# A change to a kernel

A Trainium2 kernel in Tile. Each change is traced through the code before it is run; then its result is given, and at the end why.

## The inputs

From the reference program:

~~~python
kernel_name = 'mk_gnn_resnorm_d1_gnn_r8_62d724'
~~~

The reference program's inputs, by name, type and shape:

~~~text
x: float32 [8192, 256]
src: int32 [131072]
dst: int32 [131072]
edge_attr_64: float32 [131072, 64]
L0_gnn_w_e: float32 [64, 256]
L0_gnn_b_e: float32 [256]
L0_gnn_w1: float32 [256, 256]
L0_gnn_b1: float32 [256]
L0_gnn_w2: float32 [256, 256]
L0_gnn_b2: float32 [256]
L0_gnn_bn1_g: float32 [256]
L0_gnn_bn1_b: float32 [256]
L0_gnn_in_w: float32 [768, 256]
L0_gnn_in_b: float32 [768]
L0_gnn_out_w: float32 [256, 256]
L0_gnn_out_b: float32 [256]
L0_gnn_bn2_g: float32 [256]
L0_gnn_bn2_b: float32 [256]
L0_gnn_m_w1: float32 [256, 512]
L0_gnn_m_b1: float32 [512]
L0_gnn_m_w2: float32 [512, 256]
L0_gnn_m_b2: float32 [256]
L0_gnn_bn3_g: float32 [256]
L0_gnn_bn3_b: float32 [256]
~~~

## The kernel

This version passes the check below.

~~~python
from contextlib import ExitStack
import concourse.bass as bass
import concourse.tile as tile
from concourse import mybir
from concourse.bass import ds
from concourse.masks import make_identity
from concourse._compat import with_exitstack
FP = mybir.dt.float32
I32 = mybir.dt.int32
AF = mybir.ActivationFunctionType
ALU = mybir.AluOpType
AX = mybir.AxisListType
PSUM = bass.MemoryType.PSUM
DRAM = bass.MemoryType.DRAM
PE = mybir.EngineType.PE
P = 128
N, C, E, ED, H, NPG = 8192, 256, 131072, 64, 4, 32
DH = C // H
KC = C // P
BE = 1024
NB = E // BE
NH = 4
WN = P // NH
TJ = BE // NH // P
TB = NH * TJ
QR = 32
EQ = P // QR
NPB = N // NB
WB = 160
WL = 48
CH = 512
NCH = N // CH
BPC = NB // NCH
TN = CH // P
GT = P // NPG
NX = 20
ND = 2
NV = 26
TAIL = 104
SHARE = 0.42
AGG_ROWS = N + 2 * P
TE = 8
RS = 1.0 / (1.0 + 1e-5) ** 0.5
LN_EPS = 1e-5
REST = -1.0
PAUSE = -2.0
def slack(b):
    p = min(max(0.5, b / NB), (b + 1) / NB) if b < NB // 2 else max(min(0.5, (b + 1) / NB), b / NB)
    return min(WL, -8 * (-(2 + 2 * WL * (p * (1 - p)) ** 0.5) // 8))
SLACK = [int(slack(b)) for b in range(NB)]
def first_node(b):
    return b * NPB - SLACK[b]
def window(b):
    return NPB + 2 * SLACK[b]
VECS = ["b1", "b2", "bn1_g", "bn1_b", "in_b", "out_b", "bn2_g", "bn2_b", "m_b1", "m_b2", "bn3_g", "bn3_b"]
@with_exitstack
def gnn_kernel(ctx: ExitStack, tc: tile.TileContext, x, src, dst, edge_attr, w, out):
    nc = tc.nc
    const = ctx.enter_context(tc.tile_pool(name="const", bufs=1))
    dram = ctx.enter_context(tc.tile_pool(name="dram", bufs=1, space=DRAM))
    srcd = const.tile([P, ND * NH, TJ], I32, name="srcd")
    for b in range(ND):
        for m in range(EQ):
            (nc.sync, nc.scalar)[m % 2].dma_start(
                srcd[m * QR : (m + 1) * QR, b * NH : (b + 1) * NH, :],
                src[b * BE : (b + 1) * BE].rearrange("(g j r m) -> m r g j", j=TJ, r=QR, m=EQ)[m],
            )
    ident = const.tile([P, P], FP, name="ident")
    make_identity(nc, ident)
    iota_n = const.tile([P, WB], FP, name="iota_n")
    nc.gpsimd.iota(iota_n, pattern=[[1, WB]], base=0, channel_multiplier=0, allow_small_or_imprecise_dtypes=True)
    iota_p = const.tile([P, 1], FP, name="iota_p")
    nc.gpsimd.iota(iota_p, pattern=[[0, 1]], base=0, channel_multiplier=1, allow_small_or_imprecise_dtypes=True)
    eps_t = const.tile([P, 1], FP, name="eps_t")
    nc.vector.memset(eps_t, LN_EPS)
    sel = const.tile([P, P], FP, name="sel")
    nc.vector.memset(sel, 0.0)
    for h in range(2):
        nc.vector.memset(sel[h * ED : h * ED + 1, :], 1.0)
    xb = dram.tile([N, C], FP, name="xb")
    agg = dram.tile([AGG_ROWS, C], FP, name="agg")
    srci = const.tile([P, NB, TB], I32, name="srci")
    rel = const.tile([P, NB, TB], FP, name="rel")
    wrow = const.tile([P, NB], FP, name="wrow")
    width = const.tile([1, 1], I32, name="width")
    we = const.tile([P, C], FP, name="we")
    be = const.tile([P, C], FP, name="be")
    w1 = const.tile([P, KC, C], FP, name="w1")
    w2 = const.tile([P, KC, C], FP, name="w2")
    mw1 = const.tile([P, KC, 2 * C], FP, name="mw1")
    mw2 = const.tile([P, 2 * KC, C], FP, name="mw2")
    inT = const.tile([P, KC, 3 * C], FP, name="inT")
    outT = const.tile([P, KC, C], FP, name="outT")
    nrows = sum(w[v].shape[0] // P for v in VECS)
    vec = const.tile([P, nrows], FP, name="vec")
    col = {}
    r = 0
    for v in VECS:
        n = w[v].shape[0] // P
        col[v] = (r, n)
        r += n
    def v_(name, i=0, n=1):
        return vec[:, col[name][0] + i : col[name][0] + i + n]
    bd = const.tile([P, TN, H, GT, NPG], FP, name="bd")
    s1 = const.tile([P, KC], FP, name="s1")
    s2 = const.tile([P, KC], FP, name="s2")
    s3 = const.tile([P, KC], FP, name="s3")
    s12 = const.tile([P, KC], FP, name="s12")
    cA = const.tile([P, KC], FP, name="cA")
    c3 = const.tile([P, KC], FP, name="c3")
    fast = ExitStack()
    epool = fast.enter_context(tc.tile_pool(name="edge", bufs=1))
    npool = fast.enter_context(tc.tile_pool(name="node", bufs=1))
    pps = fast.enter_context(tc.tile_pool(name="fast_ps", bufs=1, space=PSUM))
    def bank():
        return pps.tile([P, CH], FP, name="at", tag="at", bufs=3)
    def bank2():
        return pps.tile([P, 2, CH], FP, name="pe", tag="pe", bufs=2)
    xs_of = {}
    def gather(b):
        xs = epool.tile([P, NH, TJ, C], FP, name="xs", tag="xs", bufs=4)
        for h in range(NH):
            for j in range(TJ):
                idx = srcd[:, b * NH + h, j : j + 1] if b < ND else srci[:, b, h * TJ + j : h * TJ + j + 1]
                nc.gpsimd.indirect_dma_start(
                    out=xs[:, h, j, :],
                    out_offset=None,
                    in_=x if b < NX else xb[:, :],
                    in_offset=bass.IndirectOffsetOnAxis(ap=idx, axis=0),
                )
        xs_of[b] = xs
    ea_of = {}
    def load_edges(b):
        ea = ea_of[b] = epool.tile([P, QR + NH * EQ * ED], FP, name="ea", tag="ea", bufs=2)
        for j in range(TJ):
            for i in range(ED // QR):
                p0, c0 = j * ED + i * QR, (1 - i) * QR
                nc.sync.dma_start(
                    ea[p0 : p0 + QR, c0 : c0 + NH * EQ * ED].rearrange("r (g d) -> r g d", g=NH),
                    edge_attr[b * BE : (b + 1) * BE, :].rearrange("(g j r m) d -> j r g (m d)", j=TJ, r=QR, m=EQ)[j],
                )
    gather(0)
    gather(1)
    eaT_of, spots = {}, []
    def between():
        for do in spots:
            do()
    def edge_transpose(b):
        ea = ea_of.pop(b)
        eaT = eaT_of[b] = epool.tile([P, NH * EQ, QR], FP, name="eaT", tag="eaT", bufs=2)
        nc.vector.transpose(eaT, ea[:, QR:].rearrange("p (g d) -> p g d", d=ED)[:, :, :QR])
    pe_of, msg_of, oh_of, pw_of, newest = {}, {}, {}, {}, {}
    def edge_products(b, pairs=range(0, NH, 2)):
        eaT = eaT_of[b].rearrange("p (h m) r -> p h (m r)", h=NH)
        for h in pairs:
            pe = bank2().rearrange("p i (u c) -> p i u c", u=2)
            half = [slice(i * ED, (i + 1) * ED) for i in range(2)]
            if b < NX:
                for i, rows in enumerate(half):
                    nc.tensor.matmul(
                        pe[:, i], sel[rows, :], be[rows, None, :].to_broadcast([ED, 2, C]), start=True, stop=False, skip_group_check=True
                    )
            for u in range(2):
                for i, rows in enumerate(half):
                    nc.tensor.matmul(
                        pe[:, i, u, :], eaT[rows, h + u], we[rows, :], start=(b >= NX), stop=True, skip_group_check=True
                    )
            pe_of[b, h] = pe
    def next_edges(b):
        if b < NB:
            edge_transpose(b)
        if b + 2 < NB:
            load_edges(b + 2)
    def edge_messages(b, pairs=range(0, NH, 2)):
        xs = xs_of[b]
        if b not in msg_of:
            msg_of[b] = epool.tile([P, NH, TJ, C], FP, name="msg", tag="msg", bufs=3)
        msg = msg_of[b]
        n = 2 if b < NB - 1 else 1
        for h in pairs:
            pe = pe_of.pop((b, h))
            for u in range(0, 2, n):
                hs = slice(h + u, h + u + n)
                for js in [slice(0, TJ)] if n == 2 or h + u < NH - 1 else [slice(j, j + 1) for j in range(TJ)]:
                    nc.vector.tensor_add(
                        msg[:, hs, js].rearrange("p u i c -> p i u c"), pe[:, js, u : u + n, :],
                        xs[:, hs, js].rearrange("p u i c -> p i u c"),
                    )
                    nc.scalar.activation(msg[:, hs, js], msg[:, hs, js], AF.Relu)
        between()
    def edge_hot(b):
        oh = oh_of[b] = epool.tile([P, TB, WN], FP, name="oh", tag="oh", bufs=2)
        for t0 in range(0, TB, TB // 2):
            ts = slice(t0, t0 + TB // 2)
            nc.vector.tensor_tensor(
                oh[:, ts],
                iota_n[:, None, :WN].to_broadcast([P, TB // 2, WN]),
                rel[:, b, ts, None].to_broadcast([P, TB // 2, WN]),
                ALU.is_equal,
            )
    def group_sums(pw, i, b, turns):
        for h, j in turns:
            nc.tensor.matmul(
                pw[h * WN : (h + 1) * WN, i, :], oh_of[b][:, h * TJ + j, :], msg_of[b][:, h, j, :],
                start=(j == 0), stop=(j == TJ - 1), skip_group_check=True,
            )
    def some_sums(b, groups):
        if b not in pw_of:
            pw_of[b] = pps.tile([P, 2, C], FP, name="pw", tag="pw", bufs=1)
        group_sums(pw_of[b], 0, b, [(h, j) for h in groups for j in range(TJ)])
    def edge_sums(blocks):
        n = len(blocks)
        pw = pw_of.pop(blocks[0], None)
        if pw is None:
            pw = pps.tile([P, 2, C], FP, name="pw", tag="pw", bufs=1)
            for i, b in enumerate(blocks):
                group_sums(pw, i, b, [(h, j) for j in range(TJ) for h in range(NH)])
        ws = epool.tile([P, 2, C], FP, name="ws", tag="ws", bufs=2)
        newest["ws"] = nc.scalar.copy(ws[:, :n], pw[:, :n]).ins
        oh2 = epool.tile([P, 2, WB], FP, name="oh2", tag="oh2")
        for i, b in enumerate(blocks):
            wn = window(b)
            nc.vector.tensor_scalar(oh2[:, i, :wn], iota_n[:, :wn], wrow[:, b : b + 1], None, ALU.is_equal)
        return blocks, ws, oh2
    def edge_place(blocks, ws, oh2):
        l2 = pps.tile([P, KC, C], FP, name="l2", tag="pw", bufs=1)
        last = len(blocks) - 1
        n = first_node(blocks[0])
        for i, b in enumerate(blocks):
            at, wn = first_node(b) - n, window(b)
            for k in range(KC):
                nc.tensor.matmul(
                    l2[:, k, at : at + wn], ws[:, i, k * P : (k + 1) * P], oh2[:, i, :wn],
                    start=(i == 0 and k == 0), stop=(i == last), skip_group_check=True,
                )
        end = max(first_node(b) + window(b) for b in blocks)
        for c in range(max(n, 0) // CH, (min(end, N) - 1) // CH + 1):
            assert chunk[c]["v"]
            a, z = max(n, c * CH), min(end, (c + 1) * CH)
            xT = chunk[c]["xT"][:, :, a - c * CH : z - c * CH]
            newest["xT"] = nc.vector.tensor_add(xT, l2[:, :, a - n : z - n], xT).ins
    chunk = [{} for _ in range(NCH)]
    stated = [True]
    def load_nodes(n0, st, pool):
        xn = st["xn"] = pool.tile([P, TN, C], FP, name="xn", tag="xn", bufs=4)
        nc.sync.dma_start(xn, x[ds(n0, CH), :].rearrange("(t p) c -> p t c", p=P))
    with tc.tile_pool(name="setup", bufs=1) as sp:
        srci_r = npool.tile([P, BE], I32, name="srci_r", tag="y")
        nc.sync.dma_start(srci_r, src.rearrange("(s e) -> s e", s=NB))
        load_edges(0)
        dsti_r = npool.tile([P, BE], I32, name="dsti_r", tag="h1")
        for h in range(2):
            nc.sync.dma_start(we[h * ED : (h + 1) * ED, :], w["w_e"])
        load_edges(1)
        nc.sync.dma_start(be, w["b_e"][None, :].to_broadcast([P, C]))
        nc.sync.dma_start(dsti_r, dst.rearrange("(s e) -> s e", s=NB))
        in_r = npool.tile([P, 3 * KC, C], FP, name="in_r", tag="m1")
        out_r = npool.tile([P, KC, C], FP, name="out_r", tag="vn")
        vec_r = npool.tile([nrows, P], FP, name="vec_r", tag="pr")
        for v in VECS:
            r, n = col[v]
            nc.sync.dma_start(vec_r[r : r + n, :], w[v].rearrange("(r p) -> r p", p=P))
        nc.sync.dma_start(in_r, w["in_w"].rearrange("(o p) c -> p o c", p=P))
        load_nodes(0, chunk[0], npool)
        nc.sync.dma_start(out_r, w["out_w"].rearrange("(o p) c -> p o c", p=P))
        load_nodes(CH, chunk[1], npool)
        srcf = npool.tile([P, NH * TJ, EQ, QR], FP, name="srcf", tag="zT")
        nc.vector.tensor_copy(srcf, srci_r.rearrange("s (t r m) -> s t m r", r=QR, m=EQ))
        for h in range(NH):
            ps = bank()[:, : TJ * NB].rearrange("p (j s) -> p j s", j=TJ)
            for j in range(TJ):
                nc.tensor.transpose(ps[:, j, :], srcf[:, h * TJ + j].rearrange("s m r -> s (m r)"), ident)
            nc.vector.tensor_copy(srci[:, :, h * TJ : (h + 1) * TJ].rearrange("p s j -> p j s"), ps)
        for b in range(2):
            edge_transpose(b)
            load_edges(b + 2)
        edge_products(0)
        next_edges(2)
        edge_messages(0)
        nc.vector.memset(bd, 0.0)
        def turned(rows, cols, no):
            for o in range(no):
                ps = bank()[:, : KC * P].rearrange("p (k n) -> p k n", k=KC)
                for k in range(KC):
                    nc.tensor.transpose(ps[:, k, :], rows[:, o, k * P : (k + 1) * P], ident)
                nc.scalar.copy(cols[:, :, o * P : (o + 1) * P], ps)
        turned(in_r, inT, 3 * KC)
        ps = bank()[:, :nrows]
        nc.tensor.transpose(ps, vec_r, ident[:nrows, :nrows])
        nc.vector.tensor_copy(vec, ps)
        for s, g in ((s1, "bn1_g"), (s2, "bn2_g"), (s3, "bn3_g")):
            nc.vector.tensor_scalar(s, v_(g, 0, KC), RS, None, ALU.mult)
        nc.vector.tensor_add(s12, s1, s2)
        t1 = sp.tile([P, KC], FP, name="t1")
        t2 = sp.tile([P, KC], FP, name="t2")
        nc.vector.tensor_mul(t1, s1, v_("b2", 0, KC))
        nc.vector.tensor_mul(t2, s2, v_("out_b", 0, KC))
        nc.vector.tensor_add(t1, t1, v_("bn1_b", 0, KC))
        nc.vector.tensor_add(t2, t2, v_("bn2_b", 0, KC))
        nc.vector.tensor_add(cA, t1, t2)
        t3 = sp.tile([P, KC], FP, name="t3")
        nc.vector.tensor_mul(t3, s3, v_("m_b2", 0, KC))
        nc.vector.tensor_add(c3, t3, v_("bn3_b", 0, KC))
        turned(out_r, outT, KC)
        dstf = npool.tile([P, NH * TJ, EQ, QR], FP, name="dstf", tag="oT")
        nc.vector.tensor_copy(dstf, dsti_r.rearrange("s (t r m) -> s t m r", r=QR, m=EQ))
        dst3 = dstf.rearrange("s (h j) m r -> s h (j m r)", j=TJ)
        lo = sp.tile([P, NH], FP, name="lo")
        hi = sp.tile([P, NH], FP, name="hi")
        nc.vector.tensor_reduce(lo, dst3, AX.X, ALU.min)
        nc.vector.tensor_reduce(hi, dst3, AX.X, ALU.max)
        for h in range(NH):
            nc.vector.tensor_scalar(dst3[:, h], dst3[:, h], lo[:, h : h + 1], None, ALU.subtract)
        for h in range(NH):
            ps = bank()[:, : TJ * NB].rearrange("p (j s) -> p j s", j=TJ)
            for j in range(TJ):
                nc.tensor.transpose(ps[:, j, :], dstf[:, h * TJ + j].rearrange("s m r -> s (m r)"), ident)
            nc.vector.tensor_copy(rel[:, :, h * TJ : (h + 1) * TJ].rearrange("p s j -> p j s"), ps)
        base = sp.tile([P, 1], FP, name="base")
        top = sp.tile([P, 1], FP, name="top")
        wide_by = sp.tile([P, 1], FP, name="wide_by")
        ups = [b for b in range(1, NB) if SLACK[b] != SLACK[b - 1]]
        assert all(abs(SLACK[b] - SLACK[b - 1]) == 8 for b in ups)
        fell = [b for b in ups if SLACK[b] < SLACK[b - 1]]
        nc.vector.tensor_scalar(wide_by, iota_p, float(ups[0]), None, ALU.is_ge)
        for b in ups[1:]:
            nc.vector.scalar_tensor_tensor(
                wide_by, iota_p, float(b), wide_by, op0=ALU.is_lt if b in fell else ALU.is_ge, op1=ALU.add
            )
        nc.vector.tensor_scalar(wide_by, wide_by, 8.0, float(SLACK[0] - 8 * len(fell)), ALU.mult, ALU.add)
        nc.vector.tensor_scalar(base, iota_p, float(NPB), wide_by, ALU.mult, ALU.subtract)
        nc.vector.tensor_scalar(top, iota_p, float(NPB), wide_by, ALU.mult, ALU.add)
        over = sp.tile([P, 3, NH], FP, name="over")
        nc.vector.tensor_sub(over[:, 0, :], hi, lo)
        nc.vector.tensor_scalar(over[:, 0, :], over[:, 0, :], float(WN - 1), None, ALU.subtract)
        nc.vector.tensor_scalar(lo, lo, base, None, ALU.subtract)
        nc.vector.tensor_scalar(over[:, 1, :], lo, -1.0, None, ALU.mult)
        nc.vector.tensor_scalar(over[:, 2, :], hi, top, float(NPB - 1), ALU.subtract, ALU.subtract)
        worst = sp.tile([P, 1], FP, name="worst")
        nc.vector.tensor_reduce(worst, over.rearrange("p a h -> p (a h)"), AX.X, ALU.max)
        lo2 = npool.tile([P, NH, WN], FP, name="lo2", tag="qk")
        nc.vector.tensor_copy(lo2, lo[:, :, None].to_broadcast([P, NH, WN]))
        iota_w = sp.tile([P, 1], FP, name="iota_w")
        nc.vector.tensor_copy(iota_w, iota_p)
        for h in range(1, NH):
            step = sp.tile([P, 1], FP, name="step", tag="step", bufs=2)
            nc.vector.tensor_scalar(step, iota_p, float(h * WN), float(-WN), ALU.is_ge, ALU.mult)
            nc.vector.tensor_add(iota_w, iota_w, step)
        ps = bank()[:, : 2 * NB].rearrange("p (i s) -> p i s", i=2)
        nc.tensor.transpose(ps[:, 0, :], lo2.rearrange("p h n -> p (h n)"), ident)
        nc.tensor.transpose(ps[:, 1, :], worst.to_broadcast([P, P]), ident)
        nc.vector.tensor_scalar(wrow, ps[:, 0, :], iota_w, None, ALU.add)
        widthf = sp.tile([1, 1], FP, name="widthf")
        nc.vector.tensor_reduce(widthf, ps[0:1, 1, :], AX.X, ALU.max)
        nc.vector.tensor_scalar(widthf, widthf, 0.0, None, ALU.max)
        nc.vector.tensor_copy(width, widthf)
    def attention_front(n0, st, pool, bank):
        if "xn" not in st:
            load_nodes(n0, st, pool)
            yield REST
        xn = st["xn"]
        xT = st["xT"] = pool.tile([P, KC, CH], FP, name="xT", tag="xT", bufs=4)
        hA = st["hA"] = pool.tile([P, KC, CH], FP, name="hA", tag="hA", bufs=4)
        for k in range(KC):
            ps = bank()
            for t in range(TN):
                nc.tensor.transpose(ps[:, t * P : (t + 1) * P], xn[:, t, k * P : (k + 1) * P], ident)
            nc.scalar.copy(xT[:, k, :], ps)
            nc.scalar.activation(
                hA[:, k, :], xT[:, k, :], AF.Identity, scale=s12[:, k : k + 1], bias=cA[:, k : k + 1]
            )
        yield 0.9
        qk = st["qk"] = pool.tile([P, 2 * KC, CH], FP, name="qk", tag="qk")
        for o in range(2 * KC):
            ps = bank()
            for k in range(KC):
                nc.tensor.matmul(
                    ps, inT[:, k, o * P : (o + 1) * P], xT[:, k, :], start=(k == 0), stop=(k == KC - 1)
                )
            nc.scalar.activation(qk[:, o, :], ps, AF.Identity, bias=v_("in_b", o))
            st["front"] = o == 2 * KC - 1
            yield 1.7
    def attention_back(st, pool, bank, bank2):
        xT, hA, qk = st["xT"], st["hA"], st["qk"]
        vn = pool.tile([P, TN, C], FP, name="vn", tag="vn")
        for t0 in range(0, TN, 2):
            ps = bank()
            for t in range(t0, t0 + 2):
                for k in range(KC):
                    nc.tensor.matmul(
                        ps[:, (t - t0) * C : (t - t0 + 1) * C],
                        xT[:, k, t * P : (t + 1) * P],
                        inT[:, k, 2 * C :],
                        start=(k == 0),
                        stop=(k == KC - 1),
                    )
            nc.vector.tensor_copy(vn[:, t0 : t0 + 2, :].rearrange("p t c -> p (t c)"), ps)
            st["v"] = t0 + 2 == TN
            yield 1.7
        pr = pool.tile([P, TN, H, NPG], FP, name="pr", tag="pr")
        for hh in range(H // 2):
            two = bank2()
            for t in range(TN):
                for s in range(2):
                    a = t * P
                    nc.tensor.matmul(
                        two[:, s, a : a + P],
                        qk[s * DH : (s + 1) * DH, hh, a : a + P],
                        qk[s * DH : (s + 1) * DH, KC + hh, a : a + P],
                        start=True,
                        stop=True,
                    )
            two4 = two.rearrange("p s (t k) -> p s t k", t=TN)
            for g in range(GT):
                q = slice(g * NPG, (g + 1) * NPG)
                nc.scalar.copy(pr[q, :, 2 * hh : 2 * hh + 2, :].rearrange("p t s k -> p s t k"), two4[q, :, :, q])
        st["scores"] = True
        yield 1.8
        prf = pr.rearrange("p t h k -> p (t h k)")
        pr3 = pr.rearrange("p t h k -> p (t h) k")
        mx = pool.tile([P, TN * H], FP, name="mx", tag="mx")
        nc.vector.tensor_reduce(mx, pr3, AX.X, ALU.max)
        parts = [slice(a, a + H) for a in range(0, TN * H, H)]
        for q in parts:
            nc.vector.tensor_sub(pr3[:, q], pr3[:, q], mx[:, q, None].to_broadcast([P, H, NPG]))
        nc.scalar.activation(prf, prf, AF.Exp, scale=1.0 / DH**0.5)
        yield PAUSE if stated[0] else 0.0
        sm = pool.tile([P, TN * H], FP, name="sm", tag="sm")
        nc.vector.tensor_reduce(sm, pr3, AX.X, ALU.add)
        nc.vector.reciprocal(sm, sm)
        for q in parts:
            nc.vector.tensor_mul(pr3[:, q], pr3[:, q], sm[:, q, None].to_broadcast([P, H, NPG]))
        for g in range(GT):
            q = slice(g * NPG, (g + 1) * NPG)
            nc.vector.transpose(bd[q, :, :, g, :].rearrange("p t h q -> p (t h) q"), pr3[q])
        yield REST
        oT = pool.tile([P, KC, CH], FP, name="oT", tag="oT")
        for k in range(KC):
            ps = bank()
            for t in range(TN):
                for s in range(2):
                    h = 2 * k + s
                    nc.tensor.matmul(
                        ps[s * DH : (s + 1) * DH, t * P : (t + 1) * P],
                        vn[:, t, h * DH : (h + 1) * DH],
                        bd[:, t, h].rearrange("p g q -> p (g q)"),
                        start=True,
                        stop=True,
                    )
            nc.scalar.activation(oT[:, k, :], ps, AF.Identity, bias=v_("in_b", 2 * KC + k))
        yield 1.8
        for o in range(KC):
            ps = bank()
            for k in range(KC):
                nc.tensor.matmul(
                    ps, outT[:, k, o * P : (o + 1) * P], oT[:, k, :], start=(k == 0), stop=(k == KC - 1)
                )
            nc.vector.scalar_tensor_tensor(
                hA[:, o, :], ps, s2[:, o : o + 1], hA[:, o, :], op0=ALU.mult, op1=ALU.add
            )
            st["done"] = o == KC - 1
            yield 1.7
    def dense(n0, st, pool, bank, a=0, z=CH, own=("h1", "m1", "zT", "y", "")):
        assert st["done"]
        w, cs = z - a, slice(a, z)
        tiles = [(t // P, min(P, w - t)) for t in range(0, w, P)]
        whole, nt, part = w // P, len(tiles), w / CH
        groups = ([(P, slice(0, whole))] if whole else []) + ([(w % P, slice(whole, nt))] if w % P else [])
        xr = st["xn"][:, a // P : a // P + nt, :]
        tT, hA = st["xT"][:, :, cs], st["hA"][:, :, cs]
        def layer(wt, nk, o, act):
            ps = bank()[:, :w]
            for k in range(nk):
                nc.tensor.matmul(
                    ps, wt[:, k, o * P : (o + 1) * P], act[:, k, :], start=(k == 0), stop=(k == nk - 1)
                )
            return ps
        h1 = pool.tile([P, KC, w], FP, name="h1", tag=own[0])
        for o in range(KC):
            newest["relu"] = nc.scalar.activation(h1[:, o, :], layer(w1, KC, o, tT), AF.Relu, bias=v_("b1", o)).ins
            yield 1.7 * part
        for o in range(KC):
            newest["dense"] = nc.vector.scalar_tensor_tensor(
                hA[:, o, :], layer(w2, KC, o, h1), s1[:, o : o + 1], hA[:, o, :], op0=ALU.mult, op1=ALU.add
            ).ins
            yield 1.7 * part
        m1 = pool.tile([P, 2 * KC, w], FP, name="m1", tag=own[1])
        for o in range(2 * KC):
            newest["relu"] = nc.scalar.activation(m1[:, o, :], layer(mw1, KC, o, hA), AF.Relu, bias=v_("m_b1", o)).ins
            yield 1.7 * part
        zT = pool.tile([P, KC, w], FP, name="zT", tag=own[2])
        for o in range(KC):
            nc.scalar.activation(
                zT[:, o, :], hA[:, o, :], AF.Identity, scale=s3[:, o : o + 1], bias=c3[:, o : o + 1]
            )
        y = pool.tile([P, nt, C], FP, name="y", tag=own[3])
        st6 = pool.tile([P, TN, 6], FP, name="st", tag="st" + own[4])
        mv = pool.tile([P, TN, 2], FP, name="mv", tag="mv" + own[4])
        for o in range(KC):
            newest["dense"] = nc.vector.scalar_tensor_tensor(
                zT[:, o, :], layer(mw2, 2 * KC, o, m1), s3[:, o : o + 1], zT[:, o, :], op0=ALU.mult, op1=ALU.add
            ).ins
            yield 3.4 * part
        for t2 in range(0, nt, 2):
            n2 = min(2, nt - t2)
            ps = bank()[:, : n2 * C].rearrange("p (t c) -> p t c", t=n2)
            for t, wt in tiles[t2 : t2 + n2]:
                for k in range(KC):
                    nc.tensor.transpose(
                        ps[:wt, t - t2, k * P : (k + 1) * P], zT[:, k, t * P : t * P + wt], ident
                    )
            for wt, ts in groups:
                lo, hi = max(ts.start, t2), min(ts.stop, t2 + n2)
                if lo < hi:
                    nc.vector.tensor_add(y[:wt, lo:hi, :], ps[:wt, lo - t2 : hi - t2, :], xr[:wt, lo:hi, :])
        for t, wt in tiles:
            nc.vector.bn_stats(st6[:wt, t, :], y[:wt, t, :])
            nc.vector.bn_aggr(mv[:wt, t, :], st6[:wt, t, :])
        rstd = pool.tile([P, TN], FP, name="rstd", tag="rstd" + own[4])
        for wt, ts in groups:
            nc.scalar.activation(rstd[:wt, ts], mv[:wt, ts, 1], AF.Sqrt, bias=eps_t[:wt])
        st["dense"] = z == CH
        yield 0.9 * part
        for wt, ts in groups:
            nc.vector.reciprocal(rstd[:wt, ts], rstd[:wt, ts])
        for t, wt in tiles:
            nc.vector.tensor_scalar(
                y[:wt, t, :], y[:wt, t, :], mv[:wt, t, 0:1], rstd[:wt, t : t + 1], ALU.subtract, ALU.mult
            )
        for wt, ts in groups:
            n = wt * (ts.stop - ts.start)
            nc.sync.dma_start(
                out[ds(n0 + a + ts.start * P, n), :].rearrange("(t p) c -> p t c", p=wt), y[:wt, ts, :]
            )
        yield 0.0
    xp_of = {}
    steps = [[("m1", 0, 2), ("y", 2, 1)], [("h1", 3, 1), ("zT", 4, 1)], [("m1", 5, 2), ("y", 7, 1)],
             [("h1", 8, 1), ("zT", 9, 1)], [("m1", 10, 2), ("y", 12, 1)], [("h1", 13, 1), ("zT", 14, 1)],
             [("y", 15, 1)]]
    def rows(ap, c, n):
        return ap[c * CH : (c + n) * CH, :].rearrange("(p t) c -> p t c", p=P)
    def copy_load(i):
        for tag, c, n in steps[i] if i < len(steps) else []:
            xp = xp_of[c] = npool.tile([P, n * TN, C], FP, name="xp", tag=tag)
            nc.sync.dma_start(xp, rows(x, c, n))
    def copy_stream(i):
        for _, c, n in steps[i] if 0 <= i < len(steps) else []:
            xp = xp_of[c]
            for r in range(n * TN):
                nc.vector.tensor_add(xp[:, r, :], xp[:, r, :], be)
                if r == n * TN - 1:
                    nc.sync.dma_start(rows(xb, c, n), xp)
                    xp_of.pop(c)
                yield
    copying = [iter(())]
    def copy_some(n=1):
        for _ in range(n):
            next(copying[0], None)
    class Work:
        def __init__(self, n):
            self.streams = [[] for _ in range(n)]
            self.rest, self.turn, self.owed = [0] * n, 0, 0.0
            self.at, self.placed_at = [0.0] * n, 0.0
            self.paced_from, self.paced_to, self.seen, self.credit = 1e9, 0.0, 0.0, 0.0
        def add(self, stream, ready, gen):
            self.streams[stream].append((ready, gen))
        def may(self, i):
            s = self.streams[i]
            return s and not self.rest[i] and s[0][0]()
        def run(self, us):
            self.owed += us
            n = len(self.streams)
            self.rest = [max(r - 1, 0) for r in self.rest]
            while self.owed > 0:
                turns = [i % n for i in range(self.turn, self.turn + n)]
                i = next((i for i in turns if self.may(i)), None)
                if i is None:
                    break
                t = next(self.streams[i][0][1], None)
                if t is None:
                    self.streams[i].pop(0)
                elif t in (REST, PAUSE):
                    self.rest[i] = 2 if t == REST else 1
                else:
                    self.owed -= t
                    self.turn = (i + 1) % n
                    if t > 0:
                        between()
            self.owed = min(self.owed, 2.0)
        def step(self, t, until):
            if self.paced_from <= t < self.paced_to:
                self.credit += SHARE * (t - max(self.seen, self.paced_from))
                self.seen = t
                if self.credit < -0.02:
                    return min(until, t - self.credit / SHARE)
            n = len(self.streams)
            for i in [k % n for k in range(self.turn, self.turn + n)]:
                while self.streams[i] and self.streams[i][0][0]() and t >= self.at[i]:
                    d = next(self.streams[i][0][1], None)
                    if d is None:
                        self.streams[i].pop(0)
                        self.at[i] = max(self.at[i], self.placed_at)
                    elif d == REST:
                        self.at[i] = t + 6.0
                    elif d > 0:
                        t += d
                        if self.paced_from <= t:
                            self.credit -= d
                        self.at[i], self.turn = t + 0.5, (i + 1) % n
                        return t
            later = [a for a, q in zip(self.at, self.streams) if q and q[0][0]() and a > t]
            return min([until, *later])
        def finish(self):
            while any(self.streams):
                self.run(1e9)
    BACK, FRONT, DENSE, DENSE2 = range(4)
    work = Work(4)
    PER = 5.1
    PER_X = 4.2
    OTHER = ("vn", "qk", "oT", "pr", "o")
    placed = -1
    with tc.manual_schedule(engines={PE}):
        def last_of(c, z=CH):
            return max(b for b in range(NB) if first_node(b) < c * CH + z)
        def summed(c, z=CH):
            last = last_of(c, z)
            return lambda: placed >= last and chunk[c].get("done") and not xp_of and b > 2
        for c in range(NCH):
            st, before, same = chunk[c], chunk[c - 1], chunk[c - 4]
            front = attention_front(c * CH, st, npool, bank)
            if c < 2:
                next(front)
            work.add(
                FRONT,
                lambda c=c, b=before, s=same: (c < 1 or b.get("scores"))
                and (c < 4 or s.get("dense")),
                front,
            )
            work.add(BACK, lambda s=st: s.get("front"), attention_back(st, npool, bank, bank2))
            if c < NCH - 2:
                work.add(DENSE, summed(c), dense(c * CH, st, npool, bank))
        for i, c, a, z in (
            (DENSE2, NCH - 2, 0, CH // 2), (DENSE, NCH - 2, CH // 2, 3 * P), (DENSE, NCH - 2, 3 * P, CH),
            (DENSE2, NCH - 1, 0, P),
            (DENSE, NCH - 1, P, 2 * P), (DENSE2, NCH - 1, 2 * P, 3 * P), (DENSE, NCH - 1, 3 * P, CH),
        ):
            d = dense(c * CH, chunk[c], npool, bank, a, z, *([OTHER] if i == DENSE2 else []))
            ready = summed(c, z)
            if i == DENSE2:
                ready = lambda r=ready: r() and chunk[NCH - 1].get("done")
            work.add(i, ready, d)
        spots.append(copy_some)
        early = ExitStack()
        early.enter_context(tc.manual_schedule(engines={mybir.EngineType.DVE, mybir.EngineType.Activation}))
        sums, waiting = None, []
        b = 0
        while b < TAIL:
            if b == NV:
                early.close()
                stated[0] = False
            blocks, per = range(b, b + 2), 2 * (PER_X if b < NX else PER)
            copying[0] = copy_stream(b // 2 - 1)
            for i in blocks:
                if i + 2 < NB:
                    gather(i + 2)
                if 4 <= i < 8:
                    wt, name = ((w1, "w1"), (w2, "w2"), (mw1, "m_w1"), (mw2, "m_w2"))[i - 4]
                    nc.sync.dma_start(wt, w[name].rearrange("(k p) m -> p k m", p=P))
            if b:
                edge_products(b)
                edge_messages(b)
                next_edges(b + 2)
            if waiting:
                sums = edge_sums(waiting)
            waiting = list(blocks)
            if not stated[0]:
                work.run(0.2 * per)
            edge_products(b + 1)
            edge_messages(b + 1)
            next_edges(b + 3)
            if stated[0]:
                for i in blocks:
                    edge_hot(i)
                    copy_some(2)
            work.run((0.3 if stated[0] else 0.1) * per)
            copy_load(b // 2)
            if sums:
                edge_place(*sums)
                placed, sums = sums[0][-1], None
            work.run(0.2 * per)
            if not stated[0]:
                for i in blocks:
                    edge_hot(i)
            work.run(0.5 * per)
            copy_some(4 * TN)
            b += 2
        came = [7.9 + 10.035 * (i + 1) for i in range(NB)]
        t, l = came[b - 2] + 20, b - 2
        p, m, s = [b, 0], [b, 0], [b - 2, 0]
        added = dict(((i, k), came[i] - 1.2 + 2.5 * k) for i in range(b) for k in range(2))
        summed_at, bank_free = {}, t
        work.at = [t] * len(work.streams)
        work.paced_from, work.paced_to = came[115], came[124]
        def onward(at):
            at[:] = [at[0] + at[1], 1 - at[1]]
        while l < NB:
            times = [1e9] * 4
            if l < s[0]:
                times[0] = summed_at[l] + 0.7
            elif tuple(s) < tuple(m):
                i, k = s
                times[1] = max(added[i, k] + 1.2, bank_free)
                if i == NB - 1:
                    times[1] = max(came[i] + (0.2, 1.0)[k], bank_free)
            if p[0] < NB and (p[0] - 1, p[1]) < tuple(m):
                times[2] = added[p[0] - 1, p[1]]
            if tuple(m) < tuple(p):
                times[3] = came[m[0]] - 2.5 * (1 - m[1])
            if t >= times[0]:
                edge_place(*sums)
                placed = l
                t += 0.6
                bank_free = work.placed_at = t + 0.7
                l += 1
            elif t >= times[1]:
                i, k = s
                last = range(NH - 1, NH) if i == NB - 1 else range(NH // 2, NH)
                some_sums(i, last if k else range(last.start))
                t += 0.14 * TJ * (len(last) if k else last.start)
                if k:
                    sums = edge_sums([i])
                    summed_at[i] = t
                onward(s)
            elif t >= times[3]:
                with ExitStack() as behind:
                    for i in newest.values():
                        behind.enter_context(tc.issue_after(i))
                    edge_messages(m[0], (2 * m[1],))
                added[tuple(m)] = max(t, came[m[0]] - 2.5 * (1 - m[1])) + 1.3
                onward(m)
            elif t >= times[2]:
                i, k = p
                if not k and i + 2 < NB:
                    gather(i + 2)
                edge_products(i, (2 * k,))
                if k:
                    next_edges(i + 2)
                else:
                    edge_hot(i)
                t += 1.0
                onward(p)
            elif l == s[0] - 1 == NB - 1:
                t = times[0]
            else:
                t = work.step(t, min(times))
        work.finish()
    fast.close()
    wide = nc.values_load(width[0:1, 0:1])
    with tc.If(wide > 0):
        with tc.tile_pool(name="gen", bufs=1) as pool, tc.tile_pool(name="gen_ps", bufs=1, space=PSUM) as ps_pool:
            iota_g = pool.tile([P, P], FP, name="iota_g")
            nc.vector.tensor_copy(iota_g, iota_n[:, :P])
            before = pool.tile([P, P], FP, name="before")
            nc.vector.tensor_scalar(before, iota_g, iota_p, None, ALU.is_lt)
            spare = pool.tile([P, 1], FP, name="spare")
            nc.vector.tensor_scalar(spare, iota_p, float(AGG_ROWS - P), None, ALU.add)
            zeros = pool.tile([P, C], FP, name="zeros")
            nc.vector.memset(zeros, 0.0)
            nc.sync.dma_start(
                agg.rearrange("(p r) c -> p r c", p=P), zeros[:, None, :].to_broadcast([P, AGG_ROWS // P, C])
            )
            with tc.For_i(0, E, P * TE) as e0:
                ea = pool.tile([P, TE, ED], FP, name="gea")
                nc.sync.dma_start(ea, edge_attr[ds(e0, P * TE), :].rearrange("(p j) d -> p j d", j=TE))
                si = pool.tile([P, TE], I32, name="gsi")
                nc.sync.dma_start(si, src[ds(e0, P * TE)].rearrange("(p j) -> p j", j=TE))
                di = pool.tile([P, TE], I32, name="gdi")
                nc.sync.dma_start(di, dst[ds(e0, P * TE)].rearrange("(p j) -> p j", j=TE))
                df = pool.tile([P, TE], FP, name="gdf")
                nc.vector.tensor_copy(df, di)
                xs = pool.tile([P, TE, C], FP, name="gxs")
                for j in range(TE):
                    nc.gpsimd.indirect_dma_start(
                        out=xs[:, j, :],
                        out_offset=None,
                        in_=xb[:, :],
                        in_offset=bass.IndirectOffsetOnAxis(ap=si[:, j : j + 1], axis=0),
                    )
                for j in range(TE):
                    tp = ps_pool.tile([ED, P], FP, name="gtp", bufs=1)
                    nc.tensor.transpose(tp, ea[:, j, :], ident)
                    et = pool.tile([ED, P], FP, name="get", bufs=2)
                    nc.scalar.copy(et, tp)
                    pe = ps_pool.tile([P, C], FP, name="gpe", bufs=2)
                    nc.tensor.matmul(pe, et, we[:ED, :], start=True, stop=True)
                    msg = pool.tile([P, C], FP, name="gmsg", bufs=2)
                    nc.vector.tensor_add(msg, pe, xs[:, j, :])
                    nc.scalar.activation(msg, msg, AF.Relu)
                    d = df[:, j : j + 1]
                    pt = ps_pool.tile([P, P], FP, name="gpt", bufs=1)
                    nc.tensor.transpose(pt, d.to_broadcast([P, P]), ident)
                    same = pool.tile([P, P], FP, name="gsame", bufs=2)
                    nc.vector.tensor_scalar(same, pt, d, None, ALU.is_equal)
                    pw = ps_pool.tile([P, C], FP, name="gpw", bufs=2)
                    nc.tensor.matmul(pw, same, msg, start=True, stop=True)
                    ws = pool.tile([P, C], FP, name="gws", bufs=2)
                    nc.vector.tensor_copy(ws, pw)
                    dup = pool.tile([P, 4], FP, name="gdup", bufs=2)
                    scr = pool.tile([P, P], FP, name="gscr", bufs=2)
                    nc.vector.scalar_tensor_tensor(
                        scr, same, 1.0, before, op0=ALU.mult, op1=ALU.mult, accum_out=dup[:, 0:1]
                    )
                    nc.vector.tensor_scalar(dup[:, 1:2], dup[:, 0:1], 0.0, None, ALU.is_gt)
                    nc.vector.tensor_sub(dup[:, 2:3], spare, d)
                    nc.vector.tensor_mul(dup[:, 3:4], dup[:, 1:2], dup[:, 2:3])
                    wi = pool.tile([P, 1], I32, name="gwi", bufs=2)
                    nc.vector.tensor_add(wi, dup[:, 3:4], d)
                    nc.gpsimd.indirect_dma_start(
                        out=agg[:, :],
                        out_offset=bass.IndirectOffsetOnAxis(ap=wi[:, :1], axis=0),
                        in_=ws,
                        in_offset=None,
                        compute_op=ALU.add,
                    )
        with tc.tile_pool(name="gfin", bufs=1) as pool, tc.tile_pool(name="gfin_ps", bufs=1, space=PSUM) as ps_pool:
            def gbank():
                return ps_pool.tile([P, CH], FP, name="gat", tag="gat", bufs=4)
            def gbank2():
                return ps_pool.tile([P, 2, CH], FP, name="gat2", tag="gat2", bufs=2)
            with tc.For_i(0, N, CH) as n0:
                st = {}
                for _ in attention_front(n0, st, pool, gbank):
                    pass
                for _ in attention_back(st, pool, gbank, gbank2):
                    pass
                tn = pool.tile([P, TN, C], FP, name="tn")
                nc.sync.dma_start(tn, agg[ds(n0, CH), :].rearrange("(t p) c -> p t c", p=P))
                for k in range(KC):
                    ps = gbank()
                    for t in range(TN):
                        nc.tensor.transpose(ps[:, t * P : (t + 1) * P], tn[:, t, k * P : (k + 1) * P], ident)
                    nc.vector.tensor_add(st["xT"][:, k, :], ps, st["xT"][:, k, :])
                for _ in dense(n0, st, pool, gbank):
                    pass
_WEIGHTS = ["w_e", "b_e", "w1", "b1", "w2", "b2", "bn1_g", "bn1_b", "in_w", "in_b", "out_w", "out_b",
            "bn2_g", "bn2_b", "m_w1", "m_b1", "m_w2", "m_b2", "bn3_g", "bn3_b"]
_INS = ["x", "src", "dst", "edge_attr_64"] + [f"L0_gnn_{n}" for n in _WEIGHTS]
def kernel(**inputs):
    import numpy as _np
    import concourse.bacc as _bacc
    from concourse.bass_utils import run_bass_kernel_spmd as _run
    nc = _bacc.Bacc("TRN2", target_bir_lowering=False, num_devices=1)
    arrays, args = {}, {}
    for name in _INS:
        a = _np.ascontiguousarray(inputs[name])
        arrays[f"in_{name}_dram"] = a
        args[name] = nc.dram_tensor(
            f"in_{name}_dram", a.shape, mybir.dt.from_np(a.dtype), kind="ExternalInput"
        ).ap()
    out = nc.dram_tensor("out_0_dram", (N, C), FP, kind="ExternalOutput").ap()
    with tile.TileContext(nc) as tc:
        gnn_kernel(
            tc, args["x"], args["src"], args["dst"], args["edge_attr_64"],
            {n: args[f"L0_gnn_{n}"] for n in _WEIGHTS}, out,
        )
    r = _run(nc, [arrays], core_ids=[0])
    return r.results[0]["out_0_dram"]
~~~

## The check

Each version is built for the chip and then run in the instruction-level simulator with its race detector on. The run must end, and the outputs must be finite and agree with the reference within bounds. A version can fail by a data race, a semaphore race, a deadlock, NaN or inf, wrong values, a read of memory that it has not written, or a refusal by the build. The simulator fills memory that was never written with NaN and refuses most reads of bytes that still belong to an earlier tile. Tile gives a tile its slot at its first write; tiles of one tag take their slots in the order in which the code first writes them, while other ready work may be reordered; a deadlock over slots is found when the kernel is built. The race detector takes semaphore waits and drains, with what follows from them, as order. Queue order serves between TensorE's matmuls and transposes, except in the row-tile case below; on another engine it does not order a compute instruction's write after an earlier compute instruction's read, whatever the distance. It also counts as data races, when nothing orders them, two engines on one PSUM bank and 32-partition quadrant, reads included; two matmuls from different row tiles of one tiling mode into one bank and quadrant; and two Pool instructions in which different Q7 cores both read or both write the same 16 partitions, the cores being counted from each operand's start partition. A wait on an engine's compute instruction covers its earlier compute instructions. Most reads of SBUF or PSUM bytes last written under another tensor's name are refused, padding included.

## Change 1, to the kernel above

~~~diff
--- before.py
+++ after.py
@@ -108,6 +108,8 @@
     s12 = const.tile([P, KC], FP, name="s12")
     cA = const.tile([P, KC], FP, name="cA")
     c3 = const.tile([P, KC], FP, name="c3")
+    diag = const.tile([P, KC, P], FP, name="diag")
+    c3row = const.tile([P, C], FP, name="c3row")
     fast = ExitStack()
     epool = fast.enter_context(tc.tile_pool(name="edge", bufs=1))
     npool = fast.enter_context(tc.tile_pool(name="node", bufs=1))
@@ -497,9 +499,7 @@
         st6 = pool.tile([P, TN, 6], FP, name="st", tag="st" + own[4])
         mv = pool.tile([P, TN, 2], FP, name="mv", tag="mv" + own[4])
         for o in range(KC):
-            newest["dense"] = nc.vector.scalar_tensor_tensor(
-                zT[:, o, :], layer(mw2, 2 * KC, o, m1), s3[:, o : o + 1], zT[:, o, :], op0=ALU.mult, op1=ALU.add
-            ).ins
+            newest["dense"] = nc.vector.tensor_add(zT[:, o, :], layer(mw2, 2 * KC, o, m1), zT[:, o, :]).ins
             yield 3.4 * part
         for t2 in range(0, nt, 2):
             n2 = min(2, nt - t2)
@@ -532,6 +532,67 @@
             nc.sync.dma_start(
                 out[ds(n0 + a + ts.start * P, n), :].rearrange("(t p) c -> p t c", p=wt), y[:wt, ts, :]
             )
+        yield 0.0
+    def dense_rows(n0, st, pool, bank, a, own=("h1", "m1", "zT", "y", ""), ahead=False):
+        assert st["done"]
+        cs = slice(a, a + P)
+        xT, hA = st["xT"][:, :, cs], st["hA"][:, :, cs]
+        y = pool.tile([P, C], FP, name="y", tag=own[3])
+        st6 = pool.tile([P, 6], FP, name="st", tag="st" + own[4])
+        mv = pool.tile([P, 2], FP, name="mv", tag="mv" + own[4])
+        rstd = pool.tile([P, 1], FP, name="rstd", tag="rstd" + own[4])
+        nc.vector.tensor_add(y, st["xn"][:, a // P, :], c3row)
+        def sum_of_x():
+            ps = bank()[:, :C]
+            nc.tensor.matmul(ps, ident, y, start=True, stop=False, skip_group_check=True)
+            return ps
+        def layer(wt, nk, outs, act):
+            ps = [bank()[:, :P] for _ in outs]
+            for k in range(nk):
+                for i, o in enumerate(outs):
+                    nc.tensor.matmul(
+                        ps[i], wt[:, k, o * P : (o + 1) * P], act[:, k, :], start=(k == 0), stop=(k == nk - 1)
+                    )
+            return zip(outs, ps)
+        if ahead:
+            out_ps = sum_of_x()
+            yield 0.45
+        h1 = pool.tile([P, KC, P], FP, name="h1", tag=own[0])
+        for o in range(KC):
+            for _, ps in layer(w1, KC, [o], xT):
+                newest["relu"] = nc.scalar.activation(h1[:, o, :], ps, AF.Relu, bias=v_("b1", o)).ins
+            yield 0.45
+        for o, ps in layer(w2, KC, range(KC), h1):
+            newest["dense"] = nc.vector.scalar_tensor_tensor(
+                hA[:, o, :], ps, s1[:, o : o + 1], hA[:, o, :], op0=ALU.mult, op1=ALU.add
+            ).ins
+        yield 0.9
+        m1 = pool.tile([P, 2 * KC, P], FP, name="m1", tag=own[1])
+        for o0 in range(0, 2 * KC, 2):
+            for o, ps in layer(mw1, KC, range(o0, o0 + 2), hA):
+                newest["relu"] = nc.scalar.activation(m1[:, o, :], ps, AF.Relu, bias=v_("m_b1", o)).ins
+            yield 0.9
+        if not ahead:
+            out_ps = sum_of_x()
+        for k in range(KC):
+            nc.tensor.matmul(
+                out_ps[:, k * P : (k + 1) * P], hA[:, k, :], diag[:, k, :], start=False, stop=False,
+                skip_group_check=True,
+            )
+        yield 0.45 if ahead else 0.9
+        for k in range(2 * KC):
+            nc.tensor.matmul(
+                out_ps, m1[:, k, :], mw2[:, k, :], start=False, stop=(k == 2 * KC - 1), skip_group_check=True
+            )
+            if k == KC - 1:
+                yield 0.9
+        nc.vector.bn_stats(st6, out_ps)
+        nc.vector.bn_aggr(mv, st6)
+        nc.scalar.activation(rstd, mv[:, 1:2], AF.Sqrt, bias=eps_t)
+        yield 0.9
+        nc.vector.reciprocal(rstd, rstd)
+        nc.vector.tensor_scalar(y, out_ps, mv[:, 0:1], rstd, ALU.subtract, ALU.mult)
+        nc.sync.dma_start(out[ds(n0 + a, P), :], y)
         yield 0.0
     xp_of = {}
     steps = [[("m1", 0, 2), ("y", 2, 1)], [("h1", 3, 1), ("zT", 4, 1)], [("m1", 5, 2), ("y", 7, 1)],
@@ -639,12 +700,31 @@
             work.add(BACK, lambda s=st: s.get("front"), attention_back(st, npool, bank, bank2))
             if c < NCH - 2:
                 work.add(DENSE, summed(c), dense(c * CH, st, npool, bank))
+        def banks_of_last():
+            one = bank2()
+            yield one[:, 0]
+            yield bank()
+            yield bank()
+            two = bank2()
+            yield bank()
+            yield two[:, 0]
+            yield two[:, 1]
+            yield one[:, 1]
+            yield bank()
+            yield bank()
+        last_banks = banks_of_last()
         for i, c, a, z in (
             (DENSE2, NCH - 2, 0, CH // 2), (DENSE, NCH - 2, CH // 2, 3 * P), (DENSE, NCH - 2, 3 * P, CH),
             (DENSE2, NCH - 1, 0, P),
             (DENSE, NCH - 1, P, 2 * P), (DENSE2, NCH - 1, 2 * P, 3 * P), (DENSE, NCH - 1, 3 * P, CH),
         ):
-            d = dense(c * CH, chunk[c], npool, bank, a, z, *([OTHER] if i == DENSE2 else []))
+            own = [OTHER] if i == DENSE2 else []
+            if c < NCH - 1:
+                d = dense(c * CH, chunk[c], npool, bank, a, z, *own)
+            elif z < CH:
+                d = dense_rows(c * CH, chunk[c], npool, bank, a, *own)
+            else:
+                d = last_part = dense_rows(c * CH, chunk[c], npool, lambda: next(last_banks), a, ahead=True)
             ready = summed(c, z)
             if i == DENSE2:
                 ready = lambda r=ready: r() and chunk[NCH - 1].get("done")
@@ -666,6 +746,17 @@
                 if 4 <= i < 8:
                     wt, name = ((w1, "w1"), (w2, "w2"), (mw1, "m_w1"), (mw2, "m_w2"))[i - 4]
                     nc.sync.dma_start(wt, w[name].rearrange("(k p) m -> p k m", p=P))
+            if b == 12:
+                ps = bank()[:, : 2 * C].rearrange("p (i c) -> p i c", i=2)
+                for i, cols in enumerate((s3, c3)):
+                    for k in range(KC):
+                        nc.tensor.transpose(
+                            ps[:, i, k * P : (k + 1) * P], cols[:, k : k + 1].to_broadcast([P, P]), ident
+                        )
+                nc.vector.tensor_mul(mw2, mw2, ps[:, 0, None, :].to_broadcast([P, 2 * KC, C]))
+                nc.vector.tensor_copy(c3row, ps[:, 1, :])
+                for k in range(KC):
+                    nc.vector.tensor_scalar(diag[:, k], ident, s3[:, k : k + 1], None, ALU.mult)
             if b:
                 edge_products(b)
                 edge_messages(b)
@@ -707,7 +798,7 @@
             times = [1e9] * 4
             if l < s[0]:
                 times[0] = summed_at[l] + 0.7
-            elif tuple(s) < tuple(m):
+            elif (s[0], s[1] + (s[0] == NB - 1)) < tuple(m):
                 i, k = s
                 times[1] = max(added[i, k] + 1.2, bank_free)
                 if i == NB - 1:
@@ -730,6 +821,8 @@
                 if k:
                     sums = edge_sums([i])
                     summed_at[i] = t
+                elif i == NB - 1:
+                    next(last_part)
                 onward(s)
             elif t >= times[3]:
                 with ExitStack() as behind:
~~~

### Trace

1. The diff, hunk by hunk.
 - `const` gains `diag` [P, 2, 128] and `c3row` [P, 256], 1024 B each per partition.
 - `dense`: the `mw2` result is added to `zT` without the `s3` factor.
 - New `dense_rows`: `y` is written first. `out_ps` (256 columns) is held over yields, with tags `h1`, `m1`, `y`, `st`, `mv`, `rstd` or the OTHER set.
 - New `banks_of_last` draws from tags `pe` and `at`. The four parts of chunk 15 move to `dense_rows`, the last with `ahead=True`.
 - At `b == 12`: four transposes into an `at` bank; `mw2` is scaled in place; `c3row` and `diag` are written.
 - The sums condition becomes `(s[0], s[1] + (s[0] == NB - 1)) < tuple(m)`.
 - `next(last_part)` follows the first sums of block 127.

2. Space. `const` before: 41568 B. `edge`: 32768+8448+4096+24576+2048+4096+1280 = 77312. `node`: y 4096, h1 4096, m1 8192, vn 4096, pr 2048, xn 16384, zT 4096, oT 4096, qk 8192, xT 16384, hA 16384, small 448 = 88512. `setup` is about 480. The sum is 207872, plus 2048 = 209920 B. The Trainium skill's SBUF page leaves about 208 KiB = 212992 B after the descriptor scratch. It fits by about 2,900 B. PSUM stays at 3 + 4 + 1 = 8 banks.

3. Does any `dense` read `mw2` before it is scaled? The weight is loaded at i = 7 (b = 6). Chunk 0 needs `placed >= last_of(0)`. SLACK[8] = 32 gives first node 480 < 512, SLACK[9] = 32 gives 544, so last = 8. Blocks 8 and 9 are placed at b = 10, but `copy_load(5)` runs just before that and puts chunks 13 and 14 into `xp_of`, whose stream is only set at b = 12. `not xp_of` therefore holds chunk 0 back until after the scaling at the top of b = 12. The scaling comes first.

4. Are the scaled values right? The transpose of `cols[:, k : k + 1].to_broadcast([P, P])` puts s3 of channel k*128+p in column p of every partition. `mw2` has the output channel in its free dimension, so the product is s3 times weight. `zT` already holds s3*hA + c3, so `tensor_add` matches the old formula. The general path runs later with the same `dense` and the same scaled `mw2`. The DVE multiply has one PSUM input and one SBUF input, which is legal. The bank holds 2*256 fp32, exactly 2 KiB.

5. `dense_rows` algebra. Matmul gives lhsT.T @ rhs: ident and `y` give xn + c3; `hA[:, k, :]` against `diag[:, k, :]` gives s3*hA at columns k*128 on; `m1[:, k, :]` against `mw2[:, k, :]` over four k gives the rest. Node a+p sits in `xn[:, a // P, :]`, as loaded by "(t p) c". All four parts are 128 wide, so the missing `z` is harmless. Only the first matmul has start=True, covers all 256 columns and is alone in its bank. The later ones find their bits set and add. The PSUM page's accumulation rule is met.

6. `st["dense"]` is never set for chunk 15. Its readers are `chunk[c - 4]` for c up to 15, hence up to chunk 11. Closed.

7. Draws of the last part: sum_of_x 1, w1 2, w2 2, mw1 2+2 = 9. The generator yields one[:,0], bank, bank, bank, two[:,0], two[:,1], one[:,1], bank, bank = 9. It does not run dry. `out_ps` sits in one[:,0]; the mw1 output in one[:,1] is another bank, so an ACT read there does not meet PE in the `out_ps` bank. two[:,0] and two[:,1] are separate banks as well.

8. Can `at` slots deadlock with PE in fixed order? A row part holds one `out_ps` over yields, and a w2 or mw1 pair needs two more. Only DENSE and DENSE2 are alive then, since DENSE2 waits for chunk 15's `done`. The worst case is one held plus two in a pair, or two held: at most 3, and slots come from a free pool. The last part's `out_ps` uses `pe`, so it adds nothing to `at`.

9. Can `one = bank2()` wait on something behind it on PE? For s = (127, 0) the test is (127, 1) < m, so m = (128, 0): both `edge_messages` of block 127 are already emitted, and both `pe` tiles have their last readers ahead of `one`. Before this the s = (127, 0) test passed at m = (127, 1). For s = (127, 1), (127, 2) < (128, 0) holds, so the loop ends. `two` takes the other slot.

10. `next(last_part)` writes `y` of tag "y", bufs=1. Is part P..2P, on the same tag, still open? If so, its `y` release needs PE work queued behind the ident matmul: deadlock. P..2P needs placed >= 124 (7936-24 = 7912 < 7936, while block 125 starts at 7976). The call comes with placed = 126 at came[127]+0.2, about 28 µs after block 124 is placed. The part costs 0.9+0.9+1.8+0.9+0.9+0.9 = 6.3 µs. A block of 10 µs leaves about 6.3 for work, so about 18 in that stretch.

11. The backlog at 124. From 115 to 124 pacing gives about 9*4.2 = 38 µs. Ready work there is the rest of chunk 13 (about 9), chunk 14 (21) and chunk 15's 0..P (6), about 37. Before 115 about 69 µs are free for chunk 12 (21), some of chunk 13 and the last attention (18). So little is left at 124, P..2P ends well before 127, and `assert st["done"]` holds by the same count. The estimate is rough, yet the margin is about 10 µs. DENSE2's 2P..3P uses `pr`, `vn` and `qk`, so it may still be open.

12. Does the early step read anything unplaced? It reads `xn`, `c3row` and `ident` only. `xT` is read after the yield, gated by `placed >= 127`, so the final `edge_place` is emitted before it. Work.finish resumes the same generator object.

13. Tail instructions: `bn_stats(st6, out_ps)` reads 256 fp32 from PSUM with one input. `rstd` and `mv[:, 0:1]` are [P, 1] fp32 scalars. The final `tensor_scalar` overwrites `y` after PE has read it, an order Tile's tracking supplies. `c3row` and `diag` were written at b = 12 under their own names.

14. Weighing: no certain fault was met. The riskiest new access is the early write of `y` in `next(last_part)`, closed by the count in steps 10 and 11; the second is the `pe` reuse, closed by the changed condition in step 9. The forecast is a pass, with a slot deadlock as the remaining risk.

Verdict before the run: it passes the check (chance of passing: 83 in 100).

### Result

The version passed the check.

## Why change 1 passed

A near version read memory that it had not written, or went out of bounds:

~~~text
RuntimeError: Attempt to read data for sbuf tensor msg_12155 (id: 1141) accessed memory that's potentially conflicting with
  - msg_11901 (line 179, id: 1111)
~~~

From that version to this one:

~~~diff
--- before.py
+++ after.py
@@ -799,5 +799,5 @@
             if l < s[0]:
                 times[0] = summed_at[l] + 0.7
-            elif tuple(s) < tuple(m):
+            elif (s[0], s[1] + (s[0] == NB - 1)) < tuple(m):
                 i, k = s
                 times[1] = max(added[i, k] + 1.2, bank_free)
~~~

The delicate place is the early sum of block 127. With `last = range(NH - 1, NH)`, `some_sums` at k = 0 covers `range(last.start)`, heads 0, 1 and 2. Head 2 is written only by the second `edge_messages`, for pair 2. Under `tuple(s) < tuple(m)`, s = (127, 0) is admitted at m = (127, 1), before that call is emitted. Only the model clock stood between: messages are due at `came[127]`, sums at `came[i] + 0.2`. The sums branch is tested first, so a work step that carries t past both lets the matmul precede its writer. The tile already has its slot from pair 0, so head 2's bytes still belong to the earlier tile.

The near version's message fits: a `msg` read conflicting with another `msg`. The tag has `bufs=3`, so the pair is likely blocks 127 and 124; the message names no block. The new test, `(s[0], s[1] + (s[0] == NB - 1)) < tuple(m)`, gives (127, 1) < (127, 1), false, until m = (128, 0). In the starting kernel no code line forbade the early order. Likely its step costs let t land on the message first, and the costs yielded by `dense_rows` moved that.

The rule, a write emitted before the read, comes from the check and message. Nothing was run on a chip.

The trace in hindsight. The changed condition was reached for the wrong reason. Step 9 derived m = (128, 0) correctly and saw that the old test passed at m = (127, 1), but used this only for the `pe` tiles. It never noted that heads 0 to 2 are summed while head 2 is unwritten.

Step 10's "about 28 µs after block 124 is placed" is false. Placement follows `came[124]` by about 1.3 + 1.2 + 0.56 + 0.7 = 3.76, and the call is at 30.105 + 0.2, so the gap is about 26.5. Its conclusion stands.

Step 11's backlog is an estimate. The pass settles the `y` slot deadlock and `assert st["done"]`, along with the bank order. Step 2's sum of 209920 B recounts exactly.

To carry over. When a hand-ordered schedule splits a sum unevenly from its producers, as three heads against pairs of two, check that the emission condition covers every head read, without relying on modelled times that a change of step costs can shift.
